# Tensor-engine warm-up matmuls, later value projection for the first batch, and relaxed normalisation ordering in the attention block

A Trainium2 kernel in raw Bass, reviewed for correctness before it was run.

## The reference

~~~python
import numpy as np
import jax
import jax.numpy as jnp
def _softmax(x, axis=-1):
    return jax.nn.softmax(x, axis=axis)
def _gelu(x):
    return jax.nn.gelu(x, approximate=True)
def _silu(x):
    return jax.nn.silu(x)
def _sigmoid(x):
    return jax.nn.sigmoid(x)
def _layernorm(x, axis=-1, eps=1e-05):
    m = jnp.mean(x, axis=axis, keepdims=True)
    v = jnp.var(x, axis=axis, keepdims=True)
    return (x - m) / jnp.sqrt(v + eps)
def _scatter_add(tgt, idx, src, axis=0):
    return tgt.at[idx].add(src)
def _segment_sum(src, seg, n):
    return jax.ops.segment_sum(src, seg, n)
kernel_name = 'mk_conv_seq_d1_conv_nchw256_r2_2ba782'
def setup_inputs(seed: int=0):
    np.random.seed(seed)
    _w = jnp.asarray
    def _rec_inputs():
        import jax
        import jax.numpy as jnp
        _gk = jax.random.key(seed)
        x = -0.0002928 + 1 * jax.random.normal(jax.random.fold_in(_gk, 1), (4, 128, 32, 32), jnp.float32)
        return x
    x = _rec_inputs()
    def _L0_conv_setup():
        import jax, jax.numpy as jnp
        import numpy as np
        GN_GROUPS = 8
        GN_EPS = 1e-05
        def _group_norm(x, w, b):
            B, C, H, W = x.shape
            g = x.reshape(B, GN_GROUPS, C // GN_GROUPS, H * W)
            mean = g.mean(axis=(2, 3), keepdims=True)
            var = g.var(axis=(2, 3), keepdims=True)
            g = (g - mean) * jax.lax.rsqrt(var + GN_EPS)
            h = g.reshape(B, C, H * W)
            return h * w[None, :, None] + b[None, :, None]
        key = jax.random.key(seed)
        ks = jax.random.split(key, 11)
        B, C, H, W = (4, 128, 32, 32)
        s = 1.0 / np.sqrt(C)
        inp = {'x': jax.random.normal(ks[0], (B, C, H, W), dtype=jnp.float32), 'gn_w': jnp.ones((C,), jnp.float32), 'gn_b': jnp.zeros((C,), jnp.float32), 'qw': jax.random.normal(ks[1], (C, C), jnp.float32) * s, 'qb': jnp.zeros((C,), jnp.float32), 'kw': jax.random.normal(ks[2], (C, C), jnp.float32) * s, 'kb': jnp.zeros((C,), jnp.float32), 'vw': jax.random.normal(ks[3], (C, C), jnp.float32) * s, 'vb': jnp.zeros((C,), jnp.float32), 'pw': jax.random.normal(ks[4], (C, C), jnp.float32) * s, 'pb': jnp.zeros((C,), jnp.float32)}
        return inp
    _L0_conv_all = _L0_conv_setup()
    _L0_conv_in = {k: v for k, v in _L0_conv_all.items() if k in ('gn_w', 'gn_b', 'qw', 'qb', 'kw', 'kb', 'vw', 'vb', 'pw', 'pb')}
    del _L0_conv_all
    return {'x': x, 'L0_conv_gn_w': _L0_conv_in['gn_w'], 'L0_conv_gn_b': _L0_conv_in['gn_b'], 'L0_conv_qw': _L0_conv_in['qw'], 'L0_conv_qb': _L0_conv_in['qb'], 'L0_conv_kw': _L0_conv_in['kw'], 'L0_conv_kb': _L0_conv_in['kb'], 'L0_conv_vw': _L0_conv_in['vw'], 'L0_conv_vb': _L0_conv_in['vb'], 'L0_conv_pw': _L0_conv_in['pw'], 'L0_conv_pb': _L0_conv_in['pb']}
def reference(x, L0_conv_gn_w, L0_conv_gn_b, L0_conv_qw, L0_conv_qb, L0_conv_kw, L0_conv_kb, L0_conv_vw, L0_conv_vb, L0_conv_pw, L0_conv_pb):
    import jax
    import jax.numpy as jnp
    def _L0_conv_ref(x, gn_w, gn_b, qw, qb, kw, kb, vw, vb, pw, pb):
        import jax, jax.numpy as jnp
        import numpy as np
        GN_GROUPS = 8
        GN_EPS = 1e-05
        def _group_norm(x, w, b):
            B, C, H, W = x.shape
            g = x.reshape(B, GN_GROUPS, C // GN_GROUPS, H * W)
            mean = g.mean(axis=(2, 3), keepdims=True)
            var = g.var(axis=(2, 3), keepdims=True)
            g = (g - mean) * jax.lax.rsqrt(var + GN_EPS)
            h = g.reshape(B, C, H * W)
            return h * w[None, :, None] + b[None, :, None]
        B, C, H, W = x.shape
        h = _group_norm(x, gn_w, gn_b)
        q = jnp.einsum('oc,bcn->bon', qw, h) + qb[None, :, None]
        k = jnp.einsum('oc,bcn->bon', kw, h) + kb[None, :, None]
        v = jnp.einsum('oc,bcn->bon', vw, h) + vb[None, :, None]
        attn = jnp.einsum('bcn,bcm->bnm', q, k) / jnp.sqrt(jnp.asarray(C, x.dtype))
        attn = jax.nn.softmax(attn, axis=-1)
        out = jnp.einsum('bnm,bcm->bcn', attn, v)
        out = jnp.einsum('oc,bcn->bon', pw, out) + pb[None, :, None]
        return x + out.reshape(B, C, H, W)
    def _gn(v, G=32, eps=1e-05):
        B_, C_, H_, W_ = v.shape
        g = v.reshape(B_, G, C_ // G, H_, W_)
        m = jnp.mean(g, axis=(2, 3, 4), keepdims=True)
        s = jnp.var(g, axis=(2, 3, 4), keepdims=True)
        return ((g - m) / jnp.sqrt(s + eps)).reshape(v.shape)
    def _ln_c(v, eps=1e-06):
        m = jnp.mean(v, axis=1, keepdims=True)
        s = jnp.var(v, axis=1, keepdims=True)
        return (v - m) / jnp.sqrt(s + eps)
    def _ln_t(v, eps=1e-05):
        m = jnp.mean(v, axis=-1, keepdims=True)
        s = jnp.var(v, axis=-1, keepdims=True)
        return (v - m) / jnp.sqrt(s + eps)
    def _to_tokens(v):
        B_, C_, H_, W_ = v.shape
        return v.reshape(B_, C_, H_ * W_).transpose(0, 2, 1)
    def _from_tokens(t, like):
        B_, C_, H_, W_ = like.shape
        return t.transpose(0, 2, 1).reshape(B_, C_, H_, W_)
    x = _L0_conv_ref(x, L0_conv_gn_w, L0_conv_gn_b, L0_conv_qw, L0_conv_qb, L0_conv_kw, L0_conv_kb, L0_conv_vw, L0_conv_vb, L0_conv_pw, L0_conv_pb)
    return x
_drawn_inputs = setup_inputs
def setup_inputs(seed=0):
    import zlib
    import numpy as np
    out = dict(_drawn_inputs(seed))
    spreads = {'L0_conv_gn_w': (1.0, 0.2),
     'L0_conv_gn_b': (0.0, 0.1),
     'L0_conv_qb': (0.0, 0.734),
     'L0_conv_kb': (0.0, 0.8),
     'L0_conv_vb': (0.0, 0.1),
     'L0_conv_pb': (0.0, 0.1)}
    factors = {}
    for name, (base, spread) in spreads.items():
        noise = np.random.default_rng([zlib.crc32(name.encode()), seed]).standard_normal(out[name].shape)
        drawn = base * np.exp(spread * noise) if base else spread * noise
        out[name] = jnp.asarray(drawn.astype(out[name].dtype))
    for name, factor in factors.items():
        out[name] = (out[name] * factor).astype(out[name].dtype)
    return out
~~~

## The kernel before

This version passed the check below.

~~~python
from contextlib import ExitStack
import concourse.bass as bass
from concourse import mybir
from concourse.alu_op_type import AluOpType as ALU
F32 = mybir.dt.float32
F32R = mybir.dt.float32r
ACT = mybir.ActivationFunctionType
AX = mybir.AxisListType
P = 128
Q = 32
NQ = P // Q
GROUPS = 8
EPS = 1e-5
BANK = 512
LAG = 12
AHEAD = 2
V_STEP = LAG - 9
RING = 3
TAIL_SPLIT = (1, 1, 2, 1, 1, 2)
TAIL_MULTIPLIED = (1, 2, 1, 2, 2)
def build(nc, x, vectors, weights, out):
    B, C, N = x.shape
    CH = N // P
    KT = CH
    CQ = CH * Q
    HALVES = N // BANK
    PT = KT // 2
    GC = BANK // P
    VP = 2
    VT = KT // VP
    SCALE = float(C) ** -0.5
    CPG = C // GROUPS
    STEPS = B * CH
    L = B - 1
    PAIRS = CH // 2
    PN = 2 * P
    DIRECT = CH * L
    assert B > 2 and B % 2 == 0 and C == P and HALVES == 2 and 2 * NQ == CH and 2 * CQ == BANK and CQ * PT == N
    with ExitStack() as ctx:
        def sb(name, shape, dt=F32):
            return ctx.enter_context(nc.sbuf_tensor(name, shape, dt))
        def psum(name, shape):
            return ctx.enter_context(nc.psum_tensor(name, shape, F32))
        def sem(name):
            return ctx.enter_context(nc.semaphore(name))
        x_sb = sb("x_sb", [P, B, N])
        w_in = sb("w_in", [P, 4, P])
        QW, KW, PW, VW = range(4)
        cols = sb("cols", [P, 6])
        GNW, GNB, QB, KB, VB, PB = range(6)
        qb_scaled = sb("qb_scaled", [P, 1])
        out_bias = sb("out_bias", [P, 1])
        ident = sb("ident", [P, P])
        group_mean = sb("group_mean", [P, P])
        minus_half = sb("minus_half", [P, 1])
        warm = sb("warm", [P, 1])
        wqk_hi = sb("wqk_hi", [P, 2, P], F32R)
        wqk_lo = sb("wqk_lo", [P, 2, P], F32R)
        wpv = sb("wpv", [P, P])
        bn = sb("bn", [P, HALVES, 6])
        chan = sb("chan", [P, 2])
        gmean = sb("gmean", [P, 1])
        dmean = sb("dmean", [P, 1])
        cvar = sb("cvar", [P, 1])
        gvar = sb("gvar", [P, 1])
        rstd = sb("rstd", [P, 1])
        gscale = sb("gscale", [P, 1])
        gms = sb("gms", [P, 1])
        gshift = sb("gshift", [P, 1])
        h = sb("h", [P, 2, N])
        h_hi = sb("h_hi", [P, N], F32R)
        h_lo = sb("h_lo", [P, N], F32R)
        qk_hi = sb("qk_hi", [P, 2, N], F32R)
        qk_lo = sb("qk_lo", [P, 2, N], F32R)
        v_hi = sb("v_hi", [P, 2, KT, P], F32R)
        v_lo = sb("v_lo", [P, 2, KT, P], F32R)
        negmax = sb("negmax", [P, CH])
        den = sb("den", [P, CH])
        rden = sb("rden", [P, 2, CH])
        probs = sb("probs", [P, 2, N])
        pT = sb("pT", [P, NQ, KT, CQ])
        p_hi = sb("p_hi", [P, RING, PT, CQ], F32R)
        p_lo = sb("p_lo", [P, RING, PT, CQ], F32R)
        rden_bc = sb("rden_bc", [P, N])
        normed = sb("normed", [P, 2, BANK])
        vL_hi, vL_lo = (v[:, :].rearrange("p (t c) -> p t c", t=KT) for v in (h_hi, h_lo))
        rdenL_bc = h[:, (L + 1) % 2, :]
        blocks = [sb("blocks0", [P, NQ, KT, CH, Q]), None]
        with nc.sbuf_tensor("blocks1", [P, NQ, KT, CH, Q], F32) as blocks1:
            blocks[1] = blocks1
        pair_hi = sb("pair_hi", [P, 2, KT, 2, P], F32R)
        pair_lo = sb("pair_lo", [P, 2, KT, 2, P], F32R)
        S = psum("S", [P, 2, N])
        ACC = psum("ACC", [P, NQ, CQ])
        BC = psum("BC", [P, BANK])
        VT_PS = psum("VT_PS", [P, BANK])
        pair_out = [VT_PS[:, 0:PN], VT_PS[:, PN:2 * PN], VT_PS[:, 0:PN], ACC[:, 0, :]]
        x0_loaded = [sem(f"x0_loaded{f}") for f in range(HALVES)]
        xs_loaded, w_loaded, cols_loaded = map(sem, ("xs_loaded", "w_loaded", "cols_loaded"))
        ident_ready, gm_ready, half_ready = map(sem, ("ident_ready", "gm_ready", "half_ready"))
        qbs_ready, wqk_hi_ready, wqk_lo_ready = map(sem, ("qbs_ready", "wqk_hi_ready", "wqk_lo_ready"))
        pv_psum, wpv_ready, bias_ready = map(sem, ("pv_psum", "wpv_ready", "bias_ready"))
        bn_ready, chan_ready, gmean_psum, gmean_ready = map(sem, ("bn_ready", "chan_ready", "gmean_psum", "gmean_ready"))
        dmean_ready, cvar_ready, gvar_psum, gvar_ready = map(sem, ("dmean_ready", "cvar_ready", "gvar_psum", "gvar_ready"))
        rstd_ready, gscale_ready, gms_ready, gshift_ready = map(sem, ("rstd_ready", "gscale_ready", "gms_ready", "gshift_ready"))
        h_ready, h_hi_ready, h_lo_ready = map(sem, ("h_ready", "h_hi_ready", "h_lo_ready"))
        resid_ready = sem("resid_ready")
        k_psum, k_hi_ready, k_lo_ready = map(sem, ("k_psum", "k_hi_ready", "k_lo_ready"))
        q_psum, q_hi_ready, q_lo_ready = map(sem, ("q_psum", "q_hi_ready", "q_lo_ready"))
        v_psum, v_hi_ready, v_lo_ready = map(sem, ("v_psum", "v_hi_ready", "v_lo_ready"))
        scores_psum, negmax_ready, probs_ready, blocks_ready = map(sem, ("scores_psum", "negmax_ready", "probs_ready", "blocks_ready"))
        moved = [sem(f"moved{a}") for a in range(NQ)]
        MOVED = 16 * NQ
        p_hi_ready, p_lo_ready, part_done = map(sem, ("p_hi_ready", "p_lo_ready", "part_done"))
        rden_ready, bc_psum, bc_ready = map(sem, ("rden_ready", "bc_psum", "bc_ready"))
        pT_psum, pair_hi_ready, pair_lo_ready, pair_done = map(sem, ("pT_psum", "pair_hi_ready", "pair_lo_ready", "pair_done"))
        pair_normed, pair_out_ready = map(sem, ("pair_normed", "pair_out_ready"))
        normed_ready, out_ready, stored = map(sem, ("normed_ready", "out_ready", "stored"))
        def parts_of(c, lag, tail):
            t = c - CH * (L - 1) - lag
            if t < 0:
                return range(max(c - lag, 0), max(c - lag + 1, 0))
            first = CH * (L - 1) + sum(tail[:t])
            return range(first, first + sum(tail[t:t + 1]))
        def parts_split(c):
            return parts_of(c, LAG - AHEAD, TAIL_SPLIT)
        def parts_multiplied(c):
            return parts_of(c, LAG, TAIL_MULTIPLIED)
        block = ctx.enter_context(nc.Block())
        @block.sync
        def _(sp):
            for f in range(HALVES):
                cs = slice(BANK * f, BANK * (f + 1))
                sp.dma_start(x_sb[:, 0, cs], x[0, :, cs]).then_inc(x0_loaded[f], 16)
            sp.dma_start(cols[:, :], vectors).then_inc(cols_loaded, 16)
            sp.dma_start(w_in[:, :, :], weights.rearrange("n a b -> a n b")).then_inc(w_loaded, 16)
            sp.dma_start(x_sb[:, 1:B, :], x[1:B].rearrange("b c n -> c b n")).then_inc(xs_loaded, 16)
            for b in range(B):
                if b < L:
                    sp.wait_ge(blocks_ready, CH * (b + 1))
                    for a in range(NQ):
                        if b > 0:
                            sp.wait_ge(p_hi_ready, CH * (b - 1) + 2 * (a + 1))
                            sp.wait_ge(p_lo_ready, CH * (b - 1) + 2 * (a + 1))
                        for j in range(NQ):
                            sp.dma_start(pT[Q * j:Q * (j + 1), a].rearrange("p t n -> p (t n)"),
                                         blocks[b % 2][Q * a:Q * (a + 1), j].rearrange("p t c q -> p (t c q)"))\
                              .then_inc(moved[a], 16)
                if 0 < b < L:
                    sp.wait_ge(out_ready, 2 * b)
                    sp.dma_start(out[b - 1], x_sb[:, b - 1, :]).then_inc(stored, 16)
            sp.wait_ge(pair_out_ready, 2)
            sp.dma_start(out[L, :, 0:BANK], x_sb[:, L, 0:BANK]).then_inc(stored, 16)
            sp.wait_ge(out_ready, 2 * L)
            sp.dma_start(out[L - 1], x_sb[:, L - 1, :]).then_inc(stored, 16)
            for r in range(PAIRS // 2, PAIRS):
                sp.wait_ge(pair_out_ready, r + 1)
                cs = slice(PN * r, PN * (r + 1))
                sp.dma_start(out[L, :, cs], x_sb[:, L, cs]).then_inc(stored, 16)
            sp.wait_ge(stored, 16 * (B + PAIRS // 2))
        @block.tensor
        def _(pe):
            def group_means(b):
                pe.wait_ge(chan_ready, b + 1)
                pe.matmul(BC[:, 0:1], group_mean[:, :], chan[:, 0:1], start=True, stop=True).then_inc(gmean_psum, 1)
            def group_vars(b):
                pe.wait_ge(cvar_ready, b + 1)
                pe.matmul(BC[:, 2:3], group_mean[:, :], cvar[:, :], start=True, stop=True).then_inc(gvar_psum, 1)
            def project_k(b):
                if b > 0:
                    pe.wait_ge(probs_ready, CH * b - 1)
                for f in range(HALVES):
                    pe.wait_ge(h_hi_ready, HALVES * b + f + 1)
                    pe.wait_ge(h_lo_ready, HALVES * b + f + 1)
                    cs = slice(BANK * f, BANK * (f + 1))
                    pe.matmul(S[:, 0, cs], wqk_hi[:, 1, :], h_hi[:, cs], start=True, stop=False)
                    pe.matmul(S[:, 0, cs], wqk_lo[:, 1, :], h_hi[:, cs], start=False, stop=False)
                    pe.matmul(S[:, 0, cs], wqk_hi[:, 1, :], h_lo[:, cs], start=False, stop=True).then_inc(k_psum, 1)
            def project_q(b):
                if b > 0:
                    pe.wait_ge(probs_ready, CH * b)
                for f in range(HALVES):
                    cs = slice(BANK * f, BANK * (f + 1))
                    pe.matmul(S[:, 1, cs], wqk_lo[:, 0, :], h_hi[:, cs], start=True, stop=False)
                    pe.matmul(S[:, 1, cs], wqk_hi[:, 0, :], h_hi[:, cs], start=False, stop=False)
                    pe.matmul(S[:, 1, cs], wqk_hi[:, 0, :], h_lo[:, cs], start=False, stop=True).then_inc(q_psum, 1)
            def scores(c):
                b, i = c // CH, c % CH
                if i == 0:
                    pe.wait_ge(k_hi_ready, HALVES * (b + 1))
                    pe.wait_ge(k_lo_ready, HALVES * (b + 1))
                    pe.wait_ge(q_hi_ready, 2 * b + 1)
                    pe.wait_ge(q_lo_ready, 2 * b + 1)
                if i == 1:
                    pe.wait_ge(q_hi_ready, 2 * (b + 1))
                    pe.wait_ge(q_lo_ready, 2 * (b + 1))
                if c >= 2:
                    pe.wait_ge(probs_ready, c - 1)
                if c >= DIRECT + 2:
                    pe.wait_ge(pair_hi_ready, 2 * (c - 1 - DIRECT))
                    pe.wait_ge(pair_lo_ready, 2 * (c - 1 - DIRECT))
                qs = slice(P * i, P * (i + 1))
                for f in range(HALVES):
                    ks = slice(BANK * f, BANK * (f + 1))
                    pe.matmul(S[:, c % 2, ks], qk_hi[:, 0, qs], qk_hi[:, 1, ks], start=True, stop=False)
                    pe.matmul(S[:, c % 2, ks], qk_hi[:, 0, qs], qk_lo[:, 1, ks], start=False, stop=False)
                for f in range(HALVES):
                    ks = slice(BANK * f, BANK * (f + 1))
                    last = pe.matmul(S[:, c % 2, ks], qk_lo[:, 0, qs], qk_hi[:, 1, ks], start=False, stop=True)
                last.then_inc(scores_psum, 1)
            def value_part(m):
                b, n = m // CH, m % CH
                a, half = n // 2, n % 2
                if n == 0:
                    pe.wait_ge(v_hi_ready, VP * (b + 1))
                    pe.wait_ge(v_lo_ready, VP * (b + 1))
                if n % 4 == 0 and b > 0:
                    pe.wait_ge(normed_ready, 2 * (b - 1) + n // 4 + 1)
                pe.wait_ge(p_hi_ready, m + 1)
                pe.wait_ge(p_lo_ready, m + 1)
                for u in range(PT):
                    t = PT * half + u
                    pe.matmul(ACC[:, a, :], v_hi[:, b % 2, t, :], p_hi[:, m % RING, u, :], start=(t == 0), stop=False)
                    pe.matmul(ACC[:, a, :], v_hi[:, b % 2, t, :], p_lo[:, m % RING, u, :], start=False, stop=False)
                    last = pe.matmul(ACC[:, a, :], v_lo[:, b % 2, t, :], p_hi[:, m % RING, u, :],
                                     start=False, stop=(t == KT - 1))
                last.then_inc(part_done, 1)
            def broadcast_rden(k):
                b, g = k // 2, k % 2
                pe.wait_ge(rden_ready, k + 1)
                if k > 0:
                    pe.wait_ge(bc_ready, k)
                pe.wait_ge(gvar_ready, min(b + 3, B))
                for c in range(GC):
                    col = rden[:, b % 2, GC * g + c:GC * g + c + 1]
                    last = pe.transpose(BC[:, P * c:P * (c + 1)], col.to_broadcast([P, P]), ident[:, :])
                last.then_inc(bc_psum, 1)
            def transpose_probs(c):
                pe.wait_ge(probs_ready, c + 1)
                for t in range(KT):
                    last = pe.transpose(S[:, c % 2, P * t:P * (t + 1)], probs[:, c % 2, P * t:P * (t + 1)], ident[:, :])
                    if t % (KT // 2) == KT // 2 - 1:
                        last.then_inc(pT_psum, 1)
            def value_pair(r, half):
                if half == 0:
                    pe.wait_ge(v_hi_ready, VP * B)
                    pe.wait_ge(v_lo_ready, VP * B)
                    pe.wait_ge(pair_hi_ready, 4 * (r + 1))
                    pe.wait_ge(pair_lo_ready, 4 * (r + 1))
                    if r == 2:
                        pe.wait_ge(pair_normed, 2)
                    if r == 3:
                        pe.wait_ge(normed_ready, 2 * L - 1)
                for t in range(PT * half, PT * (half + 1)):
                    hi, lo = (p[:, r % 2, t].rearrange("p d q -> p (d q)") for p in (pair_hi, pair_lo))
                    pe.matmul(pair_out[r], vL_hi[:, t, :], hi, start=(t == 0), stop=False)
                    pe.matmul(pair_out[r], vL_hi[:, t, :], lo, start=False, stop=False)
                    last = pe.matmul(pair_out[r], vL_lo[:, t, :], hi, start=False, stop=(t == KT - 1))
                if half == 1:
                    last.then_inc(pair_done, 1)
            def value_tiles(b, p):
                if b + p > 0:
                    pe.wait_ge(v_hi_ready, VP * b + p)
                    pe.wait_ge(v_lo_ready, VP * b + p)
                for u in range(VT):
                    t = VT * p + u
                    last = pe.matmul(VT_PS[:, P * u:P * (u + 1)], h[:, b % 2, P * t:P * (t + 1)], wpv[:, :],
                                     start=True, stop=True)
                last.then_inc(v_psum, 1)
            pe.wait_ge(gm_ready, 3)
            group_means(0)
            group_vars(0)
            pe.wait_ge(w_loaded, 16)
            pe.wait_ge(gvar_ready, 1)
            pe.matmul(BC[:, 0:P], w_in[:, VW, :], w_in[:, PW, :], start=True, stop=True)
            pe.wait_ge(cols_loaded, 16)
            pe.matmul(BC[:, P:P + 1], w_in[:, PW, :], cols[:, VB:VB + 1], start=True, stop=True).then_inc(pv_psum, 1)
            pe.wait_ge(wqk_hi_ready, 2)
            pe.wait_ge(wqk_lo_ready, 2)
            project_k(0)
            project_q(0)
            pe.wait_ge(ident_ready, 1)
            for c in range(STEPS + 2):
                b, i = c // CH, c % CH
                if i == 0 and b < B:
                    for m in parts_multiplied(c):
                        value_part(m)
                if c < STEPS:
                    scores(c)
                if c == DIRECT + GC + 2:
                    broadcast_rden(2 * L)
                if c == STEPS:
                    broadcast_rden(2 * L + 1)
                if i != 0 or b == B:
                    for m in parts_multiplied(c)[:1]:
                        value_part(m)
                if c > DIRECT and c <= STEPS:
                    transpose_probs(c - 1)
                if i != 0 or b == B:
                    for m in parts_multiplied(c)[1:]:
                        value_part(m)
                if c >= DIRECT + 3:
                    value_pair((c - DIRECT - 3) // 2, (c - DIRECT - 3) % 2)
                if b < L and i == CH - 1:
                    project_k(b + 1)
                    project_q(b + 1)
                if 0 < b < B and i in (GC, GC + 1):
                    broadcast_rden(2 * (b - 1) + i - GC)
                if b < L and i == 2:
                    if b == 0:
                        pe.wait_ge(bias_ready, 1)
                        pe.wait_ge(wpv_ready, 1)
                    if b > 1:
                        pe.wait_ge(bc_ready, 2 * (b - 1))
                    group_means(b + 1)
                if b < L and i == 3:
                    group_vars(b + 1)
                if b < L and 0 <= i - V_STEP < VP:
                    if b == 0:
                        pe.wait_ge(wpv_ready, 1)
                    value_tiles(b, i - V_STEP)
                if b == L and i < VP:
                    value_tiles(L, i)
            value_pair(PAIRS - 1, 1)
        @block.scalar
        def _(act):
            def normalize_hi(b, f0, f1):
                act.wait_ge(gshift_ready, b + 1)
                if b > 0:
                    act.wait_ge(q_psum, HALVES * b)
                cs = slice(BANK * f0, BANK * f1)
                act.activation(h_hi[:, cs], x_sb[:, b, cs], ACT.Identity, bias=gshift[:, :], scale=gscale[:, :])\
                   .then_inc(h_hi_ready, f1 - f0)
            def add_k_bias(b):
                if b > 0:
                    act.wait_ge(scores_psum, CH * b)
                for f in range(HALVES):
                    act.wait_ge(k_psum, HALVES * b + f + 1)
                    cs = slice(BANK * f, BANK * (f + 1))
                    act.activation(qk_hi[:, 1, cs], S[:, 0, cs], ACT.Identity, bias=cols[:, KB:KB + 1])\
                       .then_inc(k_hi_ready, 1)
            def add_q_bias(b):
                for f in range(HALVES):
                    act.wait_ge(q_psum, 2 * b + f + 1)
                    cs = slice(BANK * f, BANK * (f + 1))
                    act.activation(qk_hi[:, 0, cs], S[:, 1, cs], ACT.Identity, bias=qb_scaled[:, :]).then_inc(q_hi_ready, 1)
            def exponentials(c):
                i = c % CH
                act.wait_ge(negmax_ready, c + 1)
                if c >= DIRECT + 2:
                    act.wait_ge(pT_psum, 2 * (c - 1 - DIRECT))
                elif c >= 2:
                    act.wait_ge(blocks_ready, c - 1)
                if c >= CH and i % GC == 0:
                    act.wait_ge(rden_ready, 2 * (c // CH - 1) + i // GC + 1)
                act.activation(probs[:, c % 2, :], S[:, c % 2, :], ACT.Exp, bias=negmax[:, i:i + 1],
                               accum_out=den[:, i:i + 1]).then_inc(probs_ready, 1)
            def split_probs(m):
                b, n = m // CH, m % CH
                a, half = n // 2, n % 2
                if half == 0:
                    act.wait_ge(moved[a], MOVED * (b + 1))
                if m >= RING:
                    act.wait_ge(part_done, m - RING + 1)
                    act.wait_ge(p_lo_ready, m - RING + 1)
                act.copy(p_hi[:, m % RING], pT[:, a, PT * half:PT * (half + 1), :]).then_inc(p_hi_ready, 1)
            def split_v(b, p):
                act.wait_ge(v_psum, VP * b + p + 1)
                if b == L:
                    act.copy(vL_hi[:, VT * p:VT * (p + 1), :],
                             VT_PS[:, :].rearrange("p (t c) -> p t c", t=VT)).then_inc(v_hi_ready, 1)
                    return
                if b > 1:
                    act.wait_ge(part_done, CH * (b - 1) - 1 + p)
                act.copy(v_hi[:, b % 2, VT * p:VT * (p + 1), :],
                         VT_PS[:, 0:VT * P].rearrange("p (t c) -> p t c", t=VT)).then_inc(v_hi_ready, 1)
            def split_pairs(c):
                r, d = (c - DIRECT) // 2, c % 2
                for f in range(2):
                    act.wait_ge(pT_psum, 2 * (c - DIRECT) + f + 1)
                    if c == DIRECT and f == 0:
                        for a in range(NQ):
                            act.wait_ge(moved[a], MOVED * (L - 1))
                    if r > 1:
                        act.wait_ge(pair_done, r - 1)
                        act.wait_ge(pair_lo_ready, 4 * (r - 1))
                    ts = slice(PT * f, PT * (f + 1))
                    act.copy(pair_hi[:, r % 2, ts, d, :], S[:, c % 2, BANK * f:BANK * (f + 1)]
                             .rearrange("p (t q) -> p t q", t=PT)).then_inc(pair_hi_ready, 1)
            act.wait_ge(half_ready, 1)
            act.activation(warm[:, :], minus_half[:, :], ACT.Exp)
            act.wait_ge(w_loaded, 16)
            act.mul(wqk_hi[:, 0, :], w_in[:, QW, :], SCALE).then_inc(wqk_hi_ready, 1)
            act.copy(wqk_hi[:, 1, :], w_in[:, KW, :]).then_inc(wqk_hi_ready, 1)
            for f in range(HALVES):
                normalize_hi(0, f, f + 1)
            act.wait_ge(qbs_ready, 1)
            add_k_bias(0)
            add_q_bias(0)
            for c in range(STEPS + 1):
                b, i = c // CH, c % CH
                if 0 < b < B and i == 0:
                    add_k_bias(b)
                    add_q_bias(b)
                if c > DIRECT:
                    split_pairs(c - 1)
                ahead = parts_split(c)
                for m in ahead[:1]:
                    split_probs(m)
                if c < STEPS:
                    exponentials(c)
                for m in ahead[1:]:
                    split_probs(m)
                if b < B and i == 1:
                    act.wait_ge(bias_ready, 1)
                    act.wait_ge(h_ready, HALVES * (b + 1))
                    act.wait_ge(h_hi_ready, HALVES * (b + 1))
                    act.activation(x_sb[:, b, :], x_sb[:, b, :], ACT.Identity, bias=out_bias[:, :])\
                       .then_inc(resid_ready, 1)
                if b < L and 0 <= i - V_STEP < VP:
                    split_v(b, i - V_STEP)
                if b == L and i < VP:
                    split_v(b, i)
                if 0 < b < B and i in (GC, GC + 1):
                    g = i - GC
                    act.wait_ge(bc_psum, 2 * (b - 1) + g + 1)
                    if b > 1:
                        act.wait_ge(normed_ready, 2 * (b - 1))
                    act.copy(rden_bc[:, BANK * g:BANK * (g + 1)], BC[:, :]).then_inc(bc_ready, 1)
                if c == DIRECT + GC + 2 or c == STEPS:
                    g = (c - DIRECT) // CH
                    act.wait_ge(bc_psum, 2 * L + g + 1)
                    act.wait_ge(v_psum, VP * L)
                    act.copy(rdenL_bc[:, BANK * g:BANK * (g + 1)], BC[:, :]).then_inc(bc_ready, 1)
                if b < L and i == CH - 3:
                    normalize_hi(b + 1, 0, HALVES)
        @block.vector
        def _(dve):
            def channel_stats(b, f):
                if b > 0:
                    dve.wait_ge(chan_ready, b)
                dve.bn_stats(bn[:, f, :], x_sb[:, b, BANK * f:BANK * (f + 1)]).then_inc(bn_ready, 1)
            def channel_means(b):
                dve.wait_ge(bn_ready, HALVES * (b + 1))
                if b > 0:
                    dve.wait_ge(gmean_psum, b)
                    dve.wait_ge(cvar_ready, b)
                dve.bn_aggr(chan[:, :], bn[:, :, :].rearrange("p a b -> p (a b)")).then_inc(chan_ready, 1)
            def channel_vars(b):
                dve.wait_ge(gmean_psum, b + 1)
                if b > 0:
                    dve.wait_ge(gms_ready, b)
                dve.tensor_copy(gmean[:, :], BC[:, 0:1]).then_inc(gmean_ready, 1)
                dve.wait_ge(gmean_ready, b + 1)
                dve.tensor_tensor(dmean[:, :], chan[:, 0:1], gmean[:, :], ALU.subtract).then_inc(dmean_ready, 1)
                dve.wait_ge(dmean_ready, b + 1)
                dve.scalar_tensor_tensor(cvar[:, :], dmean[:, :], dmean[:, 0:1], chan[:, 1:2], ALU.mult, ALU.add)\
                   .then_inc(cvar_ready, 1)
            def group_var(b):
                dve.wait_ge(gvar_psum, b + 1)
                dve.tensor_scalar(gvar[:, :], BC[:, 2:3], EPS, None, ALU.add).then_inc(gvar_ready, 1)
            def shift(b):
                dve.wait_ge(gscale_ready, b + 1)
                dve.tensor_tensor(gms[:, :], gmean[:, :], gscale[:, :], ALU.mult).then_inc(gms_ready, 1)
                dve.wait_ge(gms_ready, b + 1)
                dve.tensor_tensor(gshift[:, :], cols[:, GNB:GNB + 1], gms[:, :], ALU.subtract).then_inc(gshift_ready, 1)
            def normalize(b, f0, f1):
                dve.wait_ge(gshift_ready, b + 1)
                if b > 0:
                    dve.wait_ge(v_psum, VP * b)
                cs = slice(BANK * f0, BANK * f1)
                dve.tensor_scalar(h[:, b % 2, cs], x_sb[:, b, cs], gscale[:, :], gshift[:, :], ALU.mult, ALU.add)\
                   .then_inc(h_ready, f1 - f0)
            def split_k(b):
                for f in range(HALVES):
                    dve.wait_ge(k_hi_ready, HALVES * b + f + 1)
                    cs = slice(BANK * f, BANK * (f + 1))
                    dve.scalar_tensor_tensor(qk_lo[:, 1, cs], S[:, 0, cs], cols[:, KB:KB + 1], qk_hi[:, 1, cs].bitcast(F32),
                                             ALU.add, ALU.subtract).then_inc(k_lo_ready, 1)
            def split_q(b):
                for f in range(HALVES):
                    dve.wait_ge(q_hi_ready, 2 * b + f + 1)
                    cs = slice(BANK * f, BANK * (f + 1))
                    dve.scalar_tensor_tensor(qk_lo[:, 0, cs], S[:, 1, cs], qb_scaled[:, :], qk_hi[:, 0, cs].bitcast(F32),
                                             ALU.add, ALU.subtract).then_inc(q_lo_ready, 1)
            def row_max(c):
                i = c % CH
                dve.wait_ge(scores_psum, c + 1)
                dve.tensor_reduce(negmax[:, i:i + 1], S[:, c % 2, :], AX.X, ALU.max, negate=True)\
                   .then_inc(negmax_ready, 1)
            def transpose_blocks(c):
                b, i = c // CH, c % CH
                dve.wait_ge(probs_ready, c + 1)
                if i == 0 and b > 1:
                    for a in range(NQ):
                        dve.wait_ge(moved[a], MOVED * (b - 1))
                dve.transpose(blocks[b % 2][:, :, :, i, :].rearrange("p j t q -> p t j q"),
                              probs[:, c % 2, :].rearrange("p (t j q) -> p t j q", t=KT, j=NQ)).then_inc(blocks_ready, 1)
            def invert_denominators(c):
                b, i = c // CH, c % CH
                if i % GC == GC - 1:
                    g = i // GC
                    if b > 1:
                        dve.wait_ge(bc_psum, 2 * (b - 2) + g + 1)
                    dve.wait_ge(probs_ready, c + 1)
                    dve.reciprocal(rden[:, b % 2, GC * g:GC * (g + 1)], den[:, GC * g:GC * (g + 1)])\
                       .then_inc(rden_ready, 1)
            def divide(b, half):
                dve.wait_ge(part_done, CH * b + 4 * (half + 1))
                dve.wait_ge(bc_ready, 2 * (b + 1))
                if b > 0:
                    dve.wait_ge(out_ready, 2 * (b - 1) + half + 1)
                a = slice(2 * half, 2 * half + 2)
                dve.tensor_tensor(normed[:, half, :].rearrange("p (c a q) -> p c a q", c=CH, a=2),
                                  ACC[:, a, :].rearrange("p a (c q) -> p c a q", c=CH),
                                  rden_bc[:, :].rearrange("p (c a q) -> p c a q", c=CH, a=NQ)[:, :, a, :], ALU.mult)\
                   .then_inc(normed_ready, 1)
            def split_v(b, p):
                dve.wait_ge(v_hi_ready, VP * b + p + 1)
                ts = slice(VT * p, VT * (p + 1))
                hi, lo = (vL_hi, vL_lo) if b == L else (v_hi[:, b % 2], v_lo[:, b % 2])
                dve.tensor_tensor(lo[:, ts, :], VT_PS[:, :].rearrange("p (t c) -> p t c", t=VT),
                                  hi[:, ts, :].bitcast(F32), ALU.subtract).then_inc(v_lo_ready, 1)
            def split_pairs(c):
                r, d = (c - DIRECT) // 2, c % 2
                for f in range(2):
                    dve.wait_ge(pair_hi_ready, 2 * (c - DIRECT) + f + 1)
                    if r > 1:
                        dve.wait_ge(pair_done, r - 1)
                    ts = slice(PT * f, PT * (f + 1))
                    dve.tensor_tensor(pair_lo[:, r % 2, ts, d, :], S[:, c % 2, BANK * f:BANK * (f + 1)]
                                      .rearrange("p (t q) -> p t q", t=PT),
                                      pair_hi[:, r % 2, ts, d, :].bitcast(F32), ALU.subtract).then_inc(pair_lo_ready, 1)
            def finish_pair(r):
                dve.wait_ge(bc_ready, 2 * L + r // 2 + 1)
                dve.wait_ge(pair_done, max(r + 1, 2))
                cs = slice(PN * r, PN * (r + 1))
                dve.tensor_tensor(rdenL_bc[:, cs], pair_out[r], rdenL_bc[:, cs], ALU.mult).then_inc(pair_normed, 1)
                dve.wait_ge(pair_normed, r + 1)
                dve.wait_ge(resid_ready, B)
                dve.tensor_tensor(x_sb[:, L, cs], rdenL_bc[:, cs], x_sb[:, L, cs], ALU.add).then_inc(pair_out_ready, 1)
            dve.memset(minus_half[:, :], -0.5).then_inc(half_ready, 1)
            for f in range(HALVES):
                dve.wait_ge(x0_loaded[f], 16)
                channel_stats(0, f)
            channel_means(0)
            dve.wait_ge(cols_loaded, 16)
            dve.tensor_scalar(qb_scaled[:, :], cols[:, QB:QB + 1], SCALE, None, ALU.mult).then_inc(qbs_ready, 1)
            channel_vars(0)
            group_var(0)
            for w, scale in ((QW, SCALE), (KW, 1.0)):
                dve.wait_ge(wqk_hi_ready, w + 1)
                dve.scalar_tensor_tensor(wqk_lo[:, w, :], w_in[:, w, :], scale, wqk_hi[:, w, :].bitcast(F32),
                                         ALU.mult, ALU.subtract).then_inc(wqk_lo_ready, 1)
            shift(0)
            for f in range(HALVES):
                normalize(0, f, f + 1)
                dve.wait_ge(h_ready, f + 1)
                dve.wait_ge(h_hi_ready, f + 1)
                cs = slice(BANK * f, BANK * (f + 1))
                dve.tensor_tensor(h_lo[:, cs], h[:, 0, cs], h_hi[:, cs].bitcast(F32), ALU.subtract).then_inc(h_lo_ready, 1)
            dve.wait_ge(pv_psum, 1)
            dve.tensor_copy(wpv[:, :], BC[:, 0:P]).then_inc(wpv_ready, 1)
            dve.tensor_tensor(out_bias[:, :], BC[:, P:P + 1], cols[:, PB:PB + 1], ALU.add).then_inc(bias_ready, 1)
            split_k(0)
            split_q(0)
            for c in range(STEPS + 1):
                b, i = c // CH, c % CH
                if 0 < b < B and i == 0:
                    split_k(b)
                    split_q(b)
                    transpose_blocks(c - 1)
                    invert_denominators(c - 1)
                if b < L and i == 3:
                    channel_vars(b + 1)
                if c == DIRECT + 7:
                    finish_pair(0)
                    finish_pair(1)
                if c < STEPS:
                    row_max(c)
                if 0 < c <= DIRECT and i > 0:
                    transpose_blocks(c - 1)
                    invert_denominators(c - 1)
                if c > DIRECT:
                    invert_denominators(c - 1)
                    split_pairs(c - 1)
                if b < L and i == 3:
                    group_var(b + 1)
                if b < L and i == 4:
                    shift(b + 1)
                    normalize(b + 1, 0, HALVES)
                if LAG + 4 <= c < STEPS and (c - LAG) % 4 == 0:
                    m = c - LAG - 4
                    divide(m // CH, m % CH // 4)
                if b < L and i < HALVES:
                    if c == 0:
                        dve.wait_ge(xs_loaded, 16)
                    channel_stats(b + 1, i)
                if b < L and i == 1:
                    channel_means(b + 1)
                if b < L and 0 <= i - V_STEP < VP:
                    split_v(b, i - V_STEP)
                if b == L and i < VP:
                    split_v(b, i)
                if c == DIRECT + 7:
                    divide(L - 1, 0)
            divide(L - 1, 1)
            finish_pair(2)
            finish_pair(3)
        @block.gpsimd
        def _(pool):
            def group_scale(b):
                pool.wait_ge(gvar_ready, b + 1)
                if b > 0:
                    pool.wait_ge(h_ready, HALVES * b)
                    pool.wait_ge(h_hi_ready, HALVES * b)
                pool.tensor_tensor(rstd[:, :], gvar[:, :], minus_half[:, :], ALU.pow).then_inc(rstd_ready, 1)
                pool.wait_ge(rstd_ready, b + 1)
                pool.tensor_tensor(gscale[:, :], rstd[:, :], cols[:, GNW:GNW + 1], ALU.mult).then_inc(gscale_ready, 1)
            def split_h(b):
                pool.wait_ge(h_ready, HALVES * (b + 1))
                pool.wait_ge(h_hi_ready, HALVES * (b + 1))
                pool.wait_ge(q_psum, HALVES * b)
                pool.tensor_tensor(h_lo[:, :], h[:, b % 2, :], h_hi[:, :].bitcast(F32), ALU.subtract)\
                    .then_inc(h_lo_ready, HALVES)
            def split_probs(m):
                n = m % CH
                a, half = n // 2, n % 2
                pool.wait_ge(p_hi_ready, m + 1)
                pool.tensor_tensor(p_lo[:, m % RING], pT[:, a, PT * half:PT * (half + 1), :],
                                   p_hi[:, m % RING].bitcast(F32), ALU.subtract).then_inc(p_lo_ready, 1)
            def add_residual(b, half):
                pool.wait_ge(normed_ready, 2 * b + half + 1)
                pool.wait_ge(resid_ready, b + 1)
                xs = x_sb[:, b, :].rearrange("p (c h r) -> p c h r", c=CH, h=2)[:, :, half, :]
                pool.tensor_tensor(xs, normed[:, half, :].rearrange("p (c r) -> p c r", c=CH), xs, ALU.add)\
                    .then_inc(out_ready, 1)
            pool.memset(ident[:, :], 0.0).then_inc(gm_ready, 1)
            pool.wait_ge(gm_ready, 1)
            pool.affine_select(out=ident[:, :], in_=ident[:, :], compare_op=ALU.not_equal, fill=1.0, base=0,
                               pattern=[[-1, P]], channel_multiplier=1).then_inc(ident_ready, 1)
            gm = group_mean[:, :].rearrange("p (g c) -> p g c", g=GROUPS)
            pool.memset(group_mean[:, :], 1.0 / CPG).then_inc(gm_ready, 1)
            pool.wait_ge(gm_ready, 2)
            pool.affine_select(out=gm, in_=gm, compare_op=ALU.is_ge, fill=0.0, base=0,
                               pattern=[[-CPG, GROUPS], [0, CPG]], channel_multiplier=1).then_inc(ident_ready, 1)
            pool.wait_ge(ident_ready, 2)
            pool.affine_select(out=gm, in_=gm, compare_op=ALU.is_ge, fill=0.0, base=CPG - 1,
                               pattern=[[CPG, GROUPS], [0, CPG]], channel_multiplier=-1).then_inc(gm_ready, 1)
            pool.wait_ge(half_ready, 1)
            pool.wait_ge(cols_loaded, 16)
            group_scale(0)
            for c in range(STEPS + 1):
                b, i = c // CH, c % CH
                for m in parts_split(c):
                    split_probs(m)
                if b < L and i == 3:
                    group_scale(b + 1)
                if b < L and i == CH - 3:
                    split_h(b + 1)
                if c >= LAG + 4 and (c - LAG) % 4 == 0 and c < STEPS:
                    m = c - LAG - 4
                    add_residual(m // CH, m % CH // 4)
                if c == DIRECT + 7:
                    add_residual(L - 1, 0)
            add_residual(L - 1, 1)
def kernel(x, L0_conv_gn_w, L0_conv_gn_b, L0_conv_qw, L0_conv_qb, L0_conv_kw, L0_conv_kb,
           L0_conv_vw, L0_conv_vb, L0_conv_pw, L0_conv_pb):
    import numpy as np
    import concourse.bacc as bacc
    from concourse.bass_utils import run_bass_kernel_spmd
    B, C, H, W = x.shape
    given = {
        "x": np.asarray(x).reshape(B, C, H * W),
        "vectors": np.stack([L0_conv_gn_w, L0_conv_gn_b, L0_conv_qb, L0_conv_kb, L0_conv_vb, L0_conv_pb], axis=1),
        "weights": np.stack([np.transpose(L0_conv_qw), np.transpose(L0_conv_kw), np.transpose(L0_conv_pw), L0_conv_vw]),
    }
    arrays = {name: np.ascontiguousarray(a) for name, a in given.items()}
    nc = bacc.Bacc("TRN2", target_bir_lowering=False, num_devices=1)
    ins = {n: nc.dram_tensor(n, a.shape, mybir.dt.from_np(a.dtype), kind="ExternalInput").ap()
           for n, a in arrays.items()}
    out = nc.dram_tensor("out", arrays["x"].shape, F32, kind="ExternalOutput").ap()
    build(nc, **ins, out=out)
    got = run_bass_kernel_spmd(nc, [arrays], core_ids=[0])
    return got.results[0]["out"].reshape(B, C, H, W)
~~~

## The change

The change gives the tensor engine dummy identity matmuls while the kernel's prologue waits for group statistics and weights, so that its clock is already up when the first projections start. It moves the first batch's value projection from steps 3 and 4 to steps 5 and 6, out of the crowded early steps, through a helper `v_step(b)` shared by the three engines involved. Since `h` has two buffers, `normalize(b)` now waits only for the value tiles of batch `b - 2`, the last to read the buffer it overwrites. In the prologue both halves of batch 0 are normalised before either low part is formed.

~~~diff
--- before.py
+++ after.py
@@ -14,8 +14,9 @@
 BANK = 512
 LAG = 12
 AHEAD = 2
 V_STEP = LAG - 9
+WARM_UP = (12, 14)
 RING = 3
 TAIL_SPLIT = (1, 1, 2, 1, 1, 2)
 TAIL_MULTIPLIED = (1, 2, 1, 2, 2)
 def build(nc, x, vectors, weights, out):
@@ -115,8 +116,10 @@
         rden_ready, bc_psum, bc_ready = map(sem, ("rden_ready", "bc_psum", "bc_ready"))
         pT_psum, pair_hi_ready, pair_lo_ready, pair_done = map(sem, ("pT_psum", "pair_hi_ready", "pair_lo_ready", "pair_done"))
         pair_normed, pair_out_ready = map(sem, ("pair_normed", "pair_out_ready"))
         normed_ready, out_ready, stored = map(sem, ("normed_ready", "out_ready", "stored"))
+        def v_step(b):
+            return CH - VP - 1 if b == 0 else V_STEP
         def parts_of(c, lag, tail):
             t = c - CH * (L - 1) - lag
             if t < 0:
                 return range(max(c - lag, 0), max(c - lag + 1, 0))
@@ -266,16 +269,22 @@
                     t = VT * p + u
                     last = pe.matmul(VT_PS[:, P * u:P * (u + 1)], h[:, b % 2, P * t:P * (t + 1)], wpv[:, :],
                                      start=True, stop=True)
                 last.then_inc(v_psum, 1)
+            def warm_up(n):
+                pe.wait_ge(ident_ready, 1)
+                for _ in range(n):
+                    pe.matmul(VT_PS[:, 0:P], ident[:, :], ident[:, :], start=True, stop=True)
+            warm_up(WARM_UP[0])
             pe.wait_ge(gm_ready, 3)
             group_means(0)
             group_vars(0)
             pe.wait_ge(w_loaded, 16)
             pe.wait_ge(gvar_ready, 1)
             pe.matmul(BC[:, 0:P], w_in[:, VW, :], w_in[:, PW, :], start=True, stop=True)
             pe.wait_ge(cols_loaded, 16)
             pe.matmul(BC[:, P:P + 1], w_in[:, PW, :], cols[:, VB:VB + 1], start=True, stop=True).then_inc(pv_psum, 1)
+            warm_up(WARM_UP[1])
             pe.wait_ge(wqk_hi_ready, 2)
             pe.wait_ge(wqk_lo_ready, 2)
             project_k(0)
             project_q(0)
@@ -314,12 +323,12 @@
                         pe.wait_ge(bc_ready, 2 * (b - 1))
                     group_means(b + 1)
                 if b < L and i == 3:
                     group_vars(b + 1)
-                if b < L and 0 <= i - V_STEP < VP:
+                if b < L and 0 <= i - v_step(b) < VP:
                     if b == 0:
                         pe.wait_ge(wpv_ready, 1)
-                    value_tiles(b, i - V_STEP)
+                    value_tiles(b, i - v_step(b))
                 if b == L and i < VP:
                     value_tiles(L, i)
             value_pair(PAIRS - 1, 1)
         @block.scalar
@@ -416,10 +425,10 @@
                     act.wait_ge(h_ready, HALVES * (b + 1))
                     act.wait_ge(h_hi_ready, HALVES * (b + 1))
                     act.activation(x_sb[:, b, :], x_sb[:, b, :], ACT.Identity, bias=out_bias[:, :])\
                        .then_inc(resid_ready, 1)
-                if b < L and 0 <= i - V_STEP < VP:
-                    split_v(b, i - V_STEP)
+                if b < L and 0 <= i - v_step(b) < VP:
+                    split_v(b, i - v_step(b))
                 if b == L and i < VP:
                     split_v(b, i)
                 if 0 < b < B and i in (GC, GC + 1):
                     g = i - GC
@@ -465,10 +474,10 @@
                 dve.wait_ge(gms_ready, b + 1)
                 dve.tensor_tensor(gshift[:, :], cols[:, GNB:GNB + 1], gms[:, :], ALU.subtract).then_inc(gshift_ready, 1)
             def normalize(b, f0, f1):
                 dve.wait_ge(gshift_ready, b + 1)
-                if b > 0:
-                    dve.wait_ge(v_psum, VP * b)
+                if b > 1:
+                    dve.wait_ge(v_psum, VP * (b - 1))
                 cs = slice(BANK * f0, BANK * f1)
                 dve.tensor_scalar(h[:, b % 2, cs], x_sb[:, b, cs], gscale[:, :], gshift[:, :], ALU.mult, ALU.add)\
                    .then_inc(h_ready, f1 - f0)
             def split_k(b):
@@ -554,8 +563,9 @@
                                          ALU.mult, ALU.subtract).then_inc(wqk_lo_ready, 1)
             shift(0)
             for f in range(HALVES):
                 normalize(0, f, f + 1)
+            for f in range(HALVES):
                 dve.wait_ge(h_ready, f + 1)
                 dve.wait_ge(h_hi_ready, f + 1)
                 cs = slice(BANK * f, BANK * (f + 1))
                 dve.tensor_tensor(h_lo[:, cs], h[:, 0, cs], h_hi[:, cs].bitcast(F32), ALU.subtract).then_inc(h_lo_ready, 1)
@@ -597,10 +607,10 @@
                         dve.wait_ge(xs_loaded, 16)
                     channel_stats(b + 1, i)
                 if b < L and i == 1:
                     channel_means(b + 1)
-                if b < L and 0 <= i - V_STEP < VP:
-                    split_v(b, i - V_STEP)
+                if b < L and 0 <= i - v_step(b) < VP:
+                    split_v(b, i - v_step(b))
                 if b == L and i < VP:
                     split_v(b, i)
                 if c == DIRECT + 7:
                     divide(L - 1, 0)
~~~

## The check

The check is the build for the chip, then a run in the instruction-level simulator with its race detector on. The run must end, and the outputs must be finite and agree with the reference within bounds. The ways it can end:

A. it passes
B. a data race: two accesses to the same memory (SBUF, PSUM or DRAM) that nothing orders, a PSUM bank conflict among them
C. a semaphore race: a wait that different increments can meet, or an increment or clear that is not ordered with a wait and can change what the wait sees
D. deadlock or hang: instructions wait on each other for ever, whether the build finds the cycle, the simulator stops, or the run times out
E. NaN or inf turns up in an output or on the way
F. wrong values: finite, but they differ from the reference by more than the check allows
G. a read of memory that was never written or still holds another tile's data, or an access out of bounds
H. the build refuses the kernel: no space, an operand or instruction that the hardware rules do not allow, or a check of the builder such as low-precision accumulation
I. the chip stops the program with an error

## The review, before the run

Sizes: CH = KT = 8, VP = 2, L = 3, DIRECT = 24, STEPS = 32. `v_step(0)` is 5 and `v_step(1)`, `v_step(2)` are 3.

**Relaxed `h` wait (riskiest).** `normalize(b)` writes `h[:, b % 2]`.
- b = 1: buffer 1 has no earlier user, so no wait is needed.
- b = 2: `v_psum >= 2` means `value_tiles(0, 0..1)` have finished reading buffer 0. PE ran them after `project_k(0)`, which waited for `h_lo_ready` 1 and 2. The prologue's DVE reads of `h[:, 0]` are therefore covered too.
- b = 3: `v_psum >= 4` covers `value_tiles(1, ·)`. They follow `project_k(1)`, which waited for `h_lo_ready >= 4`, so Pool's `split_h(1)` read of buffer 1 is finished.
- The late alias `rdenL_bc = h[:, 0]` keeps `act.wait_ge(v_psum, VP * L)`, which is 6.

Nothing else leaned on the stronger wait. `gshift` and `gms` are protected because `group_scale` waits for `h_ready` and `h_hi_ready`. `h_hi` and `h_lo` are protected by `q_psum`. `v_lo` is protected through `v_hi_ready`, behind ACT's `part_done` wait.

**Deadlock around steps 4 to 8.** The old `v_psum >= 2` in `normalize(1)` would now hang. DVE runs it at c = 4, while PE reaches count 2 only at c = 6, behind row maxima that DVE would not have produced. The new `if b > 1` removes that edge. The trips are then:
- DVE c = 4 issues `shift(1)` and `normalize(1)` with no dependence on value tiles.
- PE c = 5 runs `scores(5)`, then `value_tiles(0, 0)`, which has no V wait.
- ACT c = 5 runs `exponentials(5)`, then `split_v(0, 0)` at `v_psum >= 1`, then `normalize_hi(1)`.
- DVE c = 5 runs `row_max(5)`, `transpose_blocks(4)`, then `split_v(0, 0)` at `v_hi_ready >= 1`.
- PE c = 6 runs `value_tiles(0, 1)`, needing counts of 1 on `v_hi_ready` and `v_lo_ready`; both come from c = 5.
- PE c = 7 runs `project_k(1)`, needing `probs_ready >= 7` from ACT c = 6, and `h_hi_ready` and `h_lo_ready` up to 4 from ACT and Pool at c = 5.

There is no cycle. `value_part(0)` first runs at c = 12 and needs `v_hi_ready >= 2`, reached at c = 6. For b ≥ 1 the positions are unchanged and waits are only loosened.

**Counts.** All three `V_STEP` uses (PE, ACT, DVE) became `v_step(b)`. Each batch still adds 2 to `v_psum`, `v_hi_ready` and `v_lo_ready`.

**Warm-up matmuls.** They read `ident` after `ident_ready >= 1`. Before, that wait came only after `gm_ready >= 3`; now it carries real weight. Pool increments `ident_ready` twice: first from the `affine_select` on `ident`, then from one on `group_mean`. Both are on one in-order queue, so count 1 means `ident` is done. The same reliance already exists for `p_lo_ready`. `ident` is not written again.

The output `VT_PS[:, 0:P]` has its own bank, with no reader before `value_tiles(0, 0)`, which overwrites it with `start=True`. ACT's first read waits for `v_psum`, a later PE increment. Repeated unsynchronised writes to one region stay on PE; the Trainium skill (PSUM page) says matmuls complete in program order. The existing accumulation chains already write the same bytes back to back. No accumulation group is open in that bank. The fp32 128×128 shape matches the existing `w_in` matmul.

**Prologue order.** Both `normalize(0, …)` calls precede the `h_lo` loop, which still waits for `h_ready >= f + 1` and `h_hi_ready >= f + 1`. Two in-order DVE increments make count 1 mean half 0. ACT's `normalize_hi(0)` depends only on `gshift_ready`, so nothing is circular.

**Safe in a line each.** `BC` ordering is untouched. SBUF, PSUM and semaphore allocations are unchanged. The arithmetic is identical and every PSUM read follows a write.

The place deserving least trust is the unsynchronised run of `start=True` writes in `warm_up`, if the detector treats them differently from accumulation.

Chances: A 90%, B 4%, C 1%, D 2%, E 0.5%, F 1%, G 0.5%, H 0.7%, I 0.3%.

Forecast: A

## The result

The version passed the check.

## An earlier try

An earlier version of this change deadlocked:

~~~text
DeadlockException: Deadlock detected!
simulate(): machine quiescent with 5 timeline(s) still parked — deadlock:
  core 0 I-1196: parked on SemWait { wait: SyncWait { sync_type: semaphore, id: 140, ant_name: Some("negmax_ready"), wait_mode: sem_ge_imm, wait_value: Some(6), wait_reg: None }, receive_overhead_ns: 4 }
  core 0 I-1591: parked on SemWait { wait: SyncWait { sync_type: semaphore, id: 136, ant_name: Some("v_psum"), wait_mode: sem_ge_imm, wait_value: Some(2), wait_reg: None }, receive_overhead_ns: 11 }
  core 0 I-1908: parked on SemWait { wait: SyncWait { sync_type: semaphore, id: 126, ant_name: Some("h_ready"), wait_mode: sem_ge_imm, wait_value: Some(4), wait_reg: None }, receive_overhead_ns: 8 }
  core 0 I-262: parked on SemWait { wait: SyncWait { sync_type: semaphore, id: 137, ant_name: Some("v_hi_ready"), wait_mode: sem_ge_imm, wait_value: Some(1), wait_reg: None }, receive_overhead_ns: 12 }
  core 0 I-58: parked on SemWait { wait: SyncWait { sync_type: semaphore, id: 142, ant_name: Some("blocks_ready"), wait_mode: sem_ge_imm, wait_value: Some(8), wait_reg: None }, receive_overhead_ns: 0 }
  Core 0: DVE waits for PE, PE waits for ACT, ACT waits for DVE.
[cut]
~~~

From that version to this one:

~~~diff
--- before.py
+++ after.py
@@ -475,8 +475,8 @@
                 dve.tensor_tensor(gshift[:, :], cols[:, GNB:GNB + 1], gms[:, :], ALU.subtract).then_inc(gshift_ready, 1)
             def normalize(b, f0, f1):
                 dve.wait_ge(gshift_ready, b + 1)
-                if b > 0:
-                    dve.wait_ge(v_psum, VP * b)
+                if b > 1:
+                    dve.wait_ge(v_psum, VP * (b - 1))
                 cs = slice(BANK * f0, BANK * f1)
                 dve.tensor_scalar(h[:, b % 2, cs], x_sb[:, b, cs], gscale[:, :], gshift[:, :], ALU.mult, ALU.add)\
                    .then_inc(h_ready, f1 - f0)
~~~

## Which parts matter

Each of these was run through the same check:

- the change without its part at lines 469 to 470 (from `if b > 0:`) of the kernel before: deadlocked ("DeadlockException: Deadlock detected! / simulate(): machine quiescent with 5 timeline(s) still parked — deadlock: /   core 0 I-1196: parked on SemWait { wait: SyncWait { sync_type: semaphore, id: 140, ant_name: Some("negmax_ready"), wait_mode: sem_ge_imm, wait_value: Some(6), wait_reg: None }, receive_overhead_ns: 4 }")

## Why

**The edge that had to go.** In the kernel before, `normalize(1)` ended its waits with `dve.wait_ge(v_psum, VP * b)`, which is 2. With `V_STEP` = 3, PE runs the value tiles of batch 0 at c = 3 and c = 4, so DVE could meet that count at c = 4. The change moves them to c = 5 and c = 6, since `v_step(0)` is 8 - 2 - 1 = 5.

The earlier try kept the old wait and deadlocked. In code order:
- DVE at c = 4 has issued `row_max(4)`, so `negmax_ready` is 5. It is parked in `normalize(1)` on `v_psum` 2, before `row_max(5)`.
- PE has run `value_tiles(0, 0)` at c = 5. It can pass `scores(6)`, which needs `probs_ready` 5. It is parked in `value_tiles(0, 1)` at c = 6 on `v_hi_ready` 1, before the second `v_psum` increment.
- ACT would raise `v_hi_ready` in `split_v(0, 0)` at c = 5. That stands after `exponentials(5)`, which is parked on `negmax_ready` 6.
- `row_max(5)` would supply that 6, and DVE cannot reach it.

The message agrees: "DVE waits for PE, PE waits for ACT, ACT waits for DVE." Pool on `h_ready` 4 (`split_h(1)`) and SP on `blocks_ready` 8 are only held up behind this. PE's `v_lo_ready` 1 would also have come from DVE at c = 5, so the cycle closes a second way. The run with lines 469 to 470 left as they were deadlocked on the same `negmax_ready` wait. `if b > 1:` takes the edge out.

**Why the looser wait still protects `h`.** `normalize(b)` writes `h[:, b % 2]`, last used by batch b - 2. Batch 1 writes a buffer with no earlier user. Batch 2 waits for `v_psum` 2 and batch 3 for 4, which are the completed tiles of batches 0 and 1. Pool's read of `h[:, 1]` in `split_h(1)` is also finished by then: the tiles of batch 1 follow `project_k(1)`, which waited for `h_lo_ready` 4.

By reading, `gvar_psum` orders these accesses too. The group variance of batch b is issued on PE at trip 8(b - 1) + 3, after the tiles of batch b - 2. The new wait may therefore be redundant; removing it was not run.

**Moving three engines together.** PE, ACT and DVE all use `v_step(b)`. Had DVE kept `V_STEP`, it would wait at c = 3 for a `v_hi_ready` that ACT raises only after `exponentials(5)`, which needs later row maxima from DVE. That is a deadlock by reading, not run. Within trip 5, DVE issues `row_max(5)` before `split_v(0, 0)`, so ACT can proceed.

**Warm-up.** `warm_up` reads `ident` after `pe.wait_ge(ident_ready, 1)`. The first of the two `ident_ready` increments belongs to the `affine_select` on `ident`, and both come from Pool in order. The output `VT_PS[:, 0:P]` has no reader until `value_tiles` has rewritten it with `start=True` and raised `v_psum`. No accumulation group is open in that bank. The pass shows the race detector accepts the repeated writes.

**Prologue.** Splitting the loop keeps `dve.wait_ge(h_ready, f + 1)` and `dve.wait_ge(h_hi_ready, f + 1)` before each `h_lo` half.

**Not settled.** Apart from the `normalize` wait, no part was left out in a run of its own. No timing is shown, so whether any part helps speed is open.

## On a chip

The pass does not show that the 12 and 14 warm-up matmuls raise the array clock: the Trainium skill's TensorE page says the clock is released by about 3.4 µs of activity in a free-running window and falls back after an idle window, so the gain may vary from run to run. Nothing shown measures this kernel on a chip.

## The review in hindsight

The forecast was right. The deciding step was "The old `v_psum >= 2` in `normalize(1)` would now hang", followed by "The new `if b > 1` removes that edge"; both the earlier try and the left-out part confirm it. The trip-by-trip walk from c = 4 to c = 7 then showed that no cycle was left.

Two small flaws remain. The review put the hang down to "row maxima that DVE would not have produced" without naming the link through ACT: `split_v(0, 0)` stands behind `exponentials(5)`. PE itself gets past `scores(6)` and stops on `v_hi_ready`. The review also gave least trust to the writes in `warm_up`, although it had called the `h` wait the riskiest place. In the runs shown, the failures came with the old wait kept.

## What to carry to other kernels

When a producer is moved to a later trip, list every wait on its semaphore and find where each waiter stands in its own engine's order. A wait that used to be met can close a cycle, as the old `v_psum` wait did here. For a buffer with two slots, find every user of the slot being overwritten (here two batches back), and check what else leans on the writer's wait before loosening it; a wait on the previous batch can be stricter than the data requires and can deadlock once the schedule shifts.
